# A change to a kernel

A Trainium2 kernel in raw Bass. Each change is traced through the code before it is run; then its result is given, and at the end why.

## The inputs

The reference program's inputs, by name, type and shape:

~~~text
x: float32 [32, 128, 128]
ctx_1024: float32 [32, 128, 128]
L0_xattn_Wq: float32 [128, 128]
L0_xattn_Wk: float32 [128, 128]
L0_xattn_Wv: float32 [128, 128]
L0_xattn_Wo: float32 [128, 128]
L0_ffn_norm_weight: float32 [128]
L0_ffn_router_w: float32 [8, 128]
L0_ffn_sw1: float32 [128, 512]
L0_ffn_sb1: float32 [512]
L0_ffn_sw2: float32 [512, 128]
L0_ffn_sb2: float32 [128]
L0_ffn_ew1: float32 [8, 128, 512]
L0_ffn_eb1: float32 [8, 512]
L0_ffn_ew2: float32 [8, 512, 128]
L0_ffn_eb2: float32 [8, 128]
L1_xattn_w_q: float32 [128, 128]
L1_xattn_w_k: float32 [128, 128]
L1_xattn_w_v: float32 [128, 128]
L1_xattn_w_o: float32 [128, 128]
L1_ffn_Wg: float32 [8, 128]
L1_ffn_ln_scale: float32 [8, 128]
L1_ffn_ln_bias: float32 [8, 128]
L1_ffn_W1: float32 [8, 128, 32]
L1_ffn_b1: float32 [8, 32]
L1_ffn_W2: float32 [8, 32, 128]
L1_ffn_b2: float32 [8, 128]
~~~

## The kernel

This version passes the check below. Parts that the changes do not touch are left out, as marked.

~~~python
from contextlib import ExitStack
import numpy as np
import concourse.bass as bass
from concourse import mybir
P = 128
B = 32
H, D = 16, 8
BLK = 8
GB = 4
G = B // GB
GT = GB * P
E0, HID = 8, 512
# ... lines 13 to 17 left out
YG = 8
# ... lines 19 to 28 left out
CHUNK = 4
HALF = B // 2
HBLK = (2 * HALF * P + E0 * (P - 1)) // P
HCHUNK = -(-HBLK // CHUNK)
HSLOT = HCHUNK * CHUNK
NBLK, NCHUNK, NSLOT = 2 * HBLK, 2 * HCHUNK, 2 * HSLOT
CHUNKS_IN = 3
CHUNKS_OUT = 2
# ... lines 37 to 45 left out
def wait(eng, sem, value):
    if not (isinstance(value, int) and value <= 0):
        eng.wait_ge(sem, value)
def slot_of(k):
    return k // HBLK * HSLOT + k % HBLK
def chunk_blocks(c):
    first = c // HCHUNK * HBLK
    return first + CHUNK * (c % HCHUNK), first + min(CHUNK * (c % HCHUNK + 1), HBLK)
class Stage:
    pass
class Kernel:
# ... lines 57 to 62 left out
    def sem(self, name):
        self.open_sems.append(self.nc.alloc_semaphore(name=name))
        return self.open_sems[-1]
# ... lines 66 to 69 left out
    def sems(self, prefix, names):
        return {n: self.sem(f"{prefix}_{n}") for n in names.split()}
    def build(self):
        nc = self.nc
        with self.ctx:
# ... lines 75 to 88 left out
            self.slots = self.sb("slots", [P, B, 2], U32)
            self.gates = self.sb("gates", [P, B, 2])
            self.zeros = self.sb("zeros", [P, P])
            self.xs = nc.dram_tensor("xs", (NSLOT * P, P), F32)
            self.ys = nc.dram_tensor("ys", (NBLK * P, P), F32)
# ... lines 94 to 104 left out
    def consts(self):
# ... lines 106 to 108 left out
        with nc.Block() as block:
            @block.gpsimd
            def _(pool):
# ... lines 112 to 122 left out
                nc.gpsimd.memset(self.slots[:], 0).then_inc(done, 1)
# ... lines 124 to 130 left out
                                channel_multiplier=1).then_inc(done, 1)
    def transpose_in(self, pe, bank, src, **kw):
        for j in range(GB):
            last = self.nc.tensor.transpose(self.psum[:, bank, j * P:(j + 1) * P], src[:, j * P:(j + 1) * P],
                                            self.ident[:])
        return last
    def attention(self, l):
        nc, ps = self.nc, self.psum
        rope = l == 0
        s = self.sems(f"a{l}", """w_in stats mv veps rstd xn xn_tr c_tr xT cT mm_q mm_k v_mm
            t1_q t2_q rot_q t1_k t2_k rot_k high_q high_k rest_q rest_k mid_q mid_k low_q low_k v_out
            zeroed head_rows head_cols p1 negmax nm_zero split_high split nm_tr nm_out
            p2 exps v_zero v_st pv u_out u_tr den y y_tr yT o_mm x_add routed0 routed""")
        x_in = [self.sem(f"a{l}_x_in{g}") for g in range(G)]
        c_in = [self.sem(f"a{l}_c_in{r}") for r in range(2)]
        stacked = [self.sem(f"a{l}_stacked{r}") for r in range(SLOTS)]
        gathered = [self.sem(f"a{l}_gathered{r}") for r in range(YG)]
        cleared = [self.sem(f"a{l}_cleared{r}") for r in range(SLOTS)]
        C_AT, V_AT, K_AT, Q_AT, X_AT = (-4, -1, -2, 0, -2) if rope else (-4, -1, -3, 2, 1)
# ... lines 150 to 156 stand in the diff
                return local.enter_context(nc.sbuf_tensor(f"a{l}_{name}", shape, dtype))
            v_all = sb("v", [P, B, P])
            parts = [sb(f"{n}_parts", [P, 2, 3, GT], BF16) for n in "qk"]
            q_stack = sb("q_stack", [P, SLOTS, BLK * GT], BF16)
            k_stack = sb("k_stack", [P, 2, SLOTS, BLK * GT], BF16)
            bn = sb("bn", [P, 2, GB, 6])
            mv = sb("mv", [P, 2, GB, 2])
            veps = sb("veps", [P, 2, GB])
            rstd = sb("rstd", [P, 2, GB])
            negmax = sb("negmax", [P, 2, 2, BLK])
            nm_cols = sb("nm_cols", [P, 2, P], BF16)
            nm_parts = nm_cols[:, :, STACK_ROWS:P].rearrange("p r (a n b) -> p r a n b", a=2, n=2)
            v_st = sb("v_st", [P, 2, 2 * V_HALF])
            v_par = v_st[:].rearrange("p r (n x) -> p r n x", n=2)[:, :, :, 0:BLK * V_COLS]
            v_heads = v_par.rearrange("p r n (m c) -> p r n m c", c=V_COLS)
            u = sb("u", [P, 2, P])
            rden = sb("rden", [P, BLK, 2])
            y = sb("y", [P, P])
            yT = sb("yT", [P, P])
            yg = sb("yg", [P, YG, 2, P]) if l == 1 else None
# ... lines 177 to 199 left out
            with nc.Block() as block:
                @block.sync
                def _(sp):
                    def load_c(g):
                        wait(sp, s["c_tr"], g - 1)
                        sp.dma_start(four(self.c_in[:, g % 2]), self.ins["ctx"][:, bass.ts(g, GB)],
# ... lines 206 to 215 left out
                    if l == 0:
                        for g in range(1, G):
                            sp.dma_start(self.x[:, bass.ts(g, GB)], self.ins["x"][:, bass.ts(g, GB)],
# ... lines 219 to 238 left out
                            load_c(g + 2)
                        if g == 0:
                            sp.wait_ge(s["zeroed"], 3)
                            for slot in range(1, SLOTS):
                                sp.dma_start(k_stack[STACK_ROWS:P, :, slot], k_stack[STACK_ROWS:P, :, 0],
                                             ).then_inc(s["head_cols"], 16)
                        for w in (1, 0):
                            for part in range(3):
                                stack(g, w, part)
                    if l == 1:
                        self.ffn1_store(sp)
                @block.gpsimd
                def _(pool):
                    if l == 0:
                        for part in range(2):
                            self.make_head_rows(pool, s["head_rows"], part)
                    nc.gpsimd.memset(nm_cols[:], 0.0).then_inc(s["nm_zero"], 1)
                    nc.gpsimd.memset(v_st[:], 0.0).then_inc(s["v_zero"], 1)
                    pool.wait_ge(s["v_zero"], 1)
                    pool.wait_ge(s["nm_zero"], 1)
# ... lines 259 to 265 stand in the diff
                                                    ).then_inc(gathered[b % YG], 16)
                    def inverse_std(g):
                        pool.wait_ge(s["mv"], GB * (g + 1))
                        nc.gpsimd.tensor_scalar(veps[:, g % 2], mv[:, g % 2, :, 1], EPS_LN, None, ALU.add).then_inc(s["veps"], 1)
                        pool.wait_ge(s["veps"], g + 1)
                        wait(pool, s["xn"], 2 * (g - 1))
                        nc.gpsimd.tensor_tensor(rstd[:, g % 2], veps[:, g % 2], self.half[:, 0:GB], ALU.pow).then_inc(s["rstd"], 1)
                    def rotate(w, g):
                        n = qk[w]
                        pool.wait_ge(s["t1_" + n], g + 1)
                        pool.wait_ge(s["t2_" + n], g + 1)
                        nc.gpsimd.tensor_tensor(rot[w][:], rot[w][:], t2[w][:], ALU.add).then_inc(s["rot_" + n], 1)
                    def remainder(w, g):
                        n = qk[w]
                        pool.wait_ge(s["high_" + n], g + 1)
                        wait(pool, s["low_" + n], g)
                        nc.gpsimd.tensor_tensor(rest[w][:], rot[w][:], parts[w][:, g % 2, 0], ALU.subtract,
                                                ).then_inc(s["rest_" + n], 1)
                    def low(w, g):
                        n = qk[w]
# ... lines 286 to 299 left out
                        wait(pool, s["nm_tr"], b - 1)
                        nc.gpsimd.tensor_copy(nm_parts[:, r, :, 0], negmax[:, r]).then_inc(s["split_high"], 1)
                        pool.wait_ge(s["split_high"], b + 1)
                        nc.gpsimd.tensor_tensor(nm_parts[:, r, :, 1], negmax[:, r], nm_parts[:, r, :, 0],
                                                ALU.subtract).then_inc(s["split"], 1)
                    for t in range(FIRST, B + 2):
                        if 0 <= t - 1 < B:
                            split(t - 1)
                        if 0 <= t - 2 < B:
                            values(t - 2)
                        for w, offset in ((1, K_AT), (0, Q_AT)):
                            g = at(t, offset + 1)
                            if rope and g is not None:
                                rotate(w, g)
                            g = at(t, offset + HIGH_AT[w])
                            if rope and g is not None:
                                remainder(w, g)
                            g = at(t, offset + MID_AT[w])
                            if g is not None:
                                low(w, g)
# ... lines 320 to 326 stand in the diff
                    if l == 1:
                        self.ffn1_pool(pool)
                @block.scalar
                def _(act):
                    def copy_c(g):
                        act.wait_ge(s["c_tr"], g + 1)
                        wait(act, s["v_mm"], g - 1)
                        wait(act, s["mm_k"], (2 if rope else 1) * (g - 1))
                        nc.scalar.activation(self.cT[:, g % 2], ps[:, B_BANK], ACT.Copy).then_inc(s["cT"], 1)
                    def copy_x(g):
                        act.wait_ge(s["xn_tr"], g + 1)
                        wait(act, s["mm_q"], (2 if rope else 1) * (g - 1))
                        nc.scalar.activation(self.xT[:, g % 2], ps[:, B_BANK], ACT.Copy).then_inc(s["xT"], 1)
                    def copy_v(g):
                        act.wait_ge(s["v_mm"], g + 1)
                        nc.scalar.activation(v_all[:, bass.ts(g, GB)], four(ps[:, B_BANK]), ACT.Copy).then_inc(s["v_out"], 1)
                    def high(w, g):
                        n = qk[w]
                        act.wait_ge(s[("rot_" if rope else "mm_") + n], g + 1)
                        if g >= 2:
# ... lines 347 to 381 left out
                    for t in range(FIRST, B + 3):
# ... lines 383 to 400 left out
                                piece(g)
                        if 0 <= t - 3 < B:
                            copy_yT(t - 3)
                        n = NSLOT * GB // B
                        if l == 0 and t >= 0 and t % GB == 1 and t < B:
                            rows = self.xs[:].rearrange("(c p) d -> p c d", p=P)
                            act.dma_start(rows[:, bass.ts(t // GB, n)], self.zeros[:].unsqueeze(1).to_broadcast([P, n, P]),
                                          ).then_inc(self.cleared_rows, 16)
                        if l == 1 and t == 4:
                            self.ffn1_weights_act(act)
                    if l == 1:
                        self.ffn1_act(act, B_BANK, A_BANK, P1_BANK, PV_BANK)
                @block.vector
                def _(dve):
                    def head_columns(slot):
                        if l == 0:
                            dve.wait_ge(s["head_rows"], 3)
                        for par in range(2):
                            rows = k_stack[STACK_ROWS:P, par, slot].rearrange("p (b j t) -> p b j t", b=BLK, j=GB)
# ... lines 420 to 440 stand in the diff
                        wait(dve, s["xn"], 2 * (g - 1))
                        nc.vector.bn_aggr(mv[:, g % 2, j], bn[:, g % 2, j]).then_inc(s["mv"], 1)
                    def norm(g, half):
                        dve.wait_ge(s["mv"], GB * (g + 1))
                        dve.wait_ge(s["rstd"], g + 1)
                        wait(dve, s["xn_tr"], g)
                        for j in (2 * half, 2 * half + 1):
                            last = nc.vector.tensor_scalar(self.xn[:, j * P:(j + 1) * P], self.x[:, GB * g + j],
                                                           mv[:, g % 2, j, 0:1], rstd[:, g % 2, j:j + 1], ALU.subtract, ALU.mult)
                        last.then_inc(s["xn"], 1)
                    def rotate(w, g):
                        n = qk[w]
                        dve.wait_ge(s["mm_" + n], 2 * g + 1)
                        wait(dve, s["high_" + n], g)
                        wait(dve, s["rest_" + n], g)
                        nc.vector.tensor_tensor(four(rot[w][:]), four(ps[:, A_BANK]), cos4, ALU.mult,
                                                ).then_inc(s["t1_" + n], 1)
                    def rotate_swapped(w, g):
                        n = qk[w]
                        dve.wait_ge(s["mm_" + n], 2 * g + 2)
                        wait(dve, s["rot_" + n], g)
                        nc.vector.tensor_tensor(four(t2[w][:]), four(ps[:, A_BANK]), sin4, ALU.mult,
# ... lines 463 to 476 left out
                    def add_x(b):
                        dve.wait_ge(s["o_mm"], b + 1)
                        nc.vector.tensor_tensor(self.x[:, b], ps[:, TAIL_BANK, 2 * P:3 * P], self.x[:, b], ALU.add,
                                                ).then_inc(s["x_add"], 1)
                    def normalise(b):
# ... lines 482 to 485 left out
                        nc.vector.tensor_tensor(y_heads, sums[:, :, :, 0:D], rden[:].unsqueeze(3).to_broadcast([P, BLK, 2, D]),
                                                ALU.mult).then_inc(s["y"], 1)
# ... lines 488 to 532 left out
                def _(pe):
# ... lines 534 to 556 left out
                    def product_v(g):
                        pe.wait_ge(s["cT"], g + 1)
                        for j in range(GB):
                            last = nc.tensor.matmul(ps[:, B_BANK, bass.ts(j, P)], self.cT[:, g % 2, bass.ts(j, P)], w_v,
# ... lines 561 to 576 left out
                    def p2(b, half):
                        pe.wait_ge(s["nm_out"], b + 1)
                        wait(pe, s["exps"], 2 * b + half)
                        for par in range(2):
                            for j in range(4):
                                blk = 4 * half + j
                                last = nc.tensor.matmul(ps[:, P2_BANK + par, bass.ts(j, P)],
                                                        k_cols(b, blk, P, par), q_cols(b, blk, P), start=True, stop=True)
                        last.then_inc(s["p2"], 1)
                    def pv(b, half):
# ... lines 587 to 592 left out
                        for par in range(2):
                            for j in range(4):
                                c0 = (V_HALF - D - 1) * par + V_COLS * (4 * half + j)
                                last = nc.tensor.matmul(ps[32 * j:32 * j + V_COLS, PV_BANK, bass.ts(half, P)],
# ... lines 597 to 607 left out
                    def transpose_u(b):
# ... lines 609 to 612 left out
                        for n in range(2):
                            last = nc.tensor.transpose(ps[:, TAIL_BANK, bass.ts(n, P)], u[:, n], self.ident[:])
# ... lines 615 to 618 left out
                    for t in range(FIRST, B + 4):
                        if t == -12:
                            pe.wait_ge(s["w_in"], 32 if rope else 16)
                        if t < 0:
                            for n in range(WARM):
                                nc.tensor.matmul(ps[:, TAIL_BANK, bass.ts(n % GB, P)], self.ident16[:], self.ident16[:],
# ... lines 625 to 654 left out
                                for back in range(1, GB):
                                    b_free(t - back)
                                piece(g)
                        if 0 <= t - 3 < B:
                            transpose_u(t - 3)
                        if 0 <= t - 2 < B:
                            p2(t - 2, 1)
                        if 0 <= t < B:
                            p1(t, 2)
                            p1(t, 3)
                        if 0 <= t - 2 < B:
                            pv(t - 2, 0)
                        if 0 <= t - 3 < B:
                            transpose_y(t - 3)
                    if l == 1:
                        self.ffn1_pe(pe, s, B_BANK, A_BANK, P1_BANK, P2_BANK, PV_BANK, TAIL_BANK)
    def ffn0(self):
        nc, ps = self.nc, self.psum
        s = self.sems("f0", """small_in b2_rows sel tri iota b1_tr b2_tr b1_out b2_out b_hi b_rest b_mid b_low rows_zero
# ... lines 674 to 680 stand in the diff
        UP_BANK, OUT_BANK, T_BANK, XT_BANK, PFX_BANK = 0, 4, 5, 6, 7
        U_BANKS, H_BANKS, X_BANKS, A_BANKS = (0, 1), (2, 3), (5, 6), (4, 7)
        XT_BANKS = (5, 4, 5, 4) + (XT_BANK,) * (G // 2)
        LOGIT_COL = 2 * E0 * HALF
        SH = E0
        W1_HI, W1_LO, W2 = 0, HID, 2 * HID
        xn = self.x_norm
        xT, outT = self.temp[:, 0:2], self.temp[:, 2]
        with ExitStack() as local:
            def sb(name, shape, dtype=F32):
                return local.enter_context(nc.sbuf_tensor(f"f0_{name}", shape, dtype))
            b1 = sb("b1", [P, NE * HB])
            b2 = sb("b2", [NE, P])
            rw = sb("rw", [P, E0])
            nw = sb("nw", [P, 1])
            b2s = sb("b2s", [P, 1])
            b_src = sb("b_src", [NE * HB + NE, P])
            b_rest = sb("b_rest", [NE * HB + NE, P])
            b_parts = sb("b_parts", [NE * HB + NE, 3, P], BF16)
# ... lines 700 to 714 left out
            left = spare[:, 0:E0 * HALF].rearrange("p (b e) -> p b e", e=E0)
            eq = spare[:, E0 * HALF:2 * E0 * HALF].rearrange("p (b e) -> p b e", e=E0)
            m0 = sb("m0", [P, B, E0])
            m1 = sb("m1", [P, B, E0])
            mask = sb("mask", [P, 2, E0, HALF], BF16)
# ... lines 720 to 723 left out
            run = spare[:, 2 * E0 * HALF:3 * E0 * HALF]
            pos = self.temp[:, 3, 0:E0 * HALF]
            small = sb("small", [P, 10, E0])
            slotf = sb("slotf", [P, B, 2])
            after = sb("after", [1, HSLOT, E0 - 1], BF16)
            blockf = sb("blockf", [1, HSLOT])
            block_of = sb("block_of", [1, NSLOT], U32)
            w_in = sb("w_in", [P, 2, 2, HID])
            ws_hi, ws_lo = (sb(f"ws_{n}", [P, 2, HID], F32R) for n in ("hi", "lo"))
            w = sb("w", [P, E0, 4 * HID], F32R)
            x_hi, x_lo = (sb(f"x_{n}", [P, G, GT], F32R) for n in ("hi", "lo"))
            h_hi, h_lo = (sb(f"h_{n}", [P, HB, GT], F32R) for n in ("hi", "lo"))
            hid = sb("hid", [P, HB, GT])
            chunks = xn[:, 0:CHUNKS_IN * CHUNK]
            y_out = hid[:, 2:4].rearrange("p r (c n) -> p (r c) n", n=P)
            xs_rows = self.xs[:].rearrange("(c p) d -> p c d", p=P)
            ys_rows = self.ys[:].rearrange("(c p) d -> p c d", p=P)
            def w_halves(e, k, lo):
                if e == SH:
                    return (ws_lo if lo else ws_hi)[:, k]
                if k == 0:
                    return w[:, e, lo * HID:(lo + 1) * HID]
                return w[:, e, W2:].rearrange("p (b h n) -> p h b n", b=HB, h=2)[:, lo]
            def w_raw(slot, e, k):
                if k == 1 and e != SH:
                    return w_in[:, slot, k].rearrange("p (b n) -> p b n", b=HB)
# ... lines 750 to 755 stand in the diff
                    for dst, name in ((b1[:], "f0_b1"), (b2[:], "f0_b2"), (rw[:], "f0_rw"), (nw[:], "f0_nw")):
                        sp.dma_start(dst, self.ins[name]).then_inc(s["small_in"], 16)
                    sp.dma_start(b_src[NE * HB:], self.ins["f0_b2"]).then_inc(s["b2_rows"], 16)
                    for n, e in enumerate(order):
                        if n >= 2:
                            sp.wait_ge(s["w_lo"], 2 * n - 2)
                        for k, name in enumerate(("f0_w1", "f0_w2")):
                            sp.dma_start(w_in[:, n % 2, k], self.ins[name][:, e]).then_inc(experts_in[n % 2], 16)
                        if n == 3:
                            sp.wait_ge(s["b_low"], 1)
                            sp.wait_ge(s["rows_zero"], 2)
                            for part in range(3):
                                sp.dma_start(b1_rows[part:part + 1].rearrange("o e n -> o (e n)"), b_parts[0:E0 * HB, part]
                                             ).then_inc(s["rows_in"], 16)
                                sp.dma_start(b2_rows[part:part + 1].rearrange("o e n -> o (e n)"), b_parts[NE * HB:NE * HB + E0, part]
                                             ).then_inc(s["rows_in"], 16)
                    def load(c):
                        first, end = chunk_blocks(c)
                        r = c % CHUNKS_IN * CHUNK
                        sp.dma_start(chunks[:, r:r + end - first], xs_rows[:, first:end]).then_inc(chunk_in[c % CHUNKS_IN], 16)
                    for c in range(NCHUNK):
                        if c % HCHUNK == 0:
                            sp.wait_ge(self.scattered[c // HCHUNK], 16 * 2 * HALF)
# ... lines 779 to 781 left out
                        if c + CHUNKS_IN < NCHUNK:
                            if (c + CHUNKS_IN) // HCHUNK == 1:
                                sp.wait_ge(self.scattered[1], 16 * 2 * HALF)
                            sp.wait_ge(s["bx_tr"], chunk_blocks(c)[1])
                            load(c + CHUNKS_IN)
                        first, end = chunk_blocks(c)
                        r = c % CHUNKS_OUT * CHUNK
                        sp.wait_ge(s["by"], end)
                        sp.dma_start(ys_rows[:, first:end], y_out[:, r:r + end - first]).then_inc(stored[c % CHUNKS_OUT], 16)
                    for r in range(CHUNKS_OUT):
                        sp.wait_ge(stored[r], 16 * len(range(r, NCHUNK, CHUNKS_OUT)))
                @block.gpsimd
                def _(pool):
# ... lines 795 to 802 left out
                    def scales(g):
                        pool.wait_ge(s["mv"], g + 1)
                        nc.gpsimd.tensor_scalar(veps[:, bass.ts(g, GB)], mv[:, bass.ts(g, GB), 1], 1.0 + EPS_RMS,
                                                EPS_LN * EPS_RMS, ALU.mult, ALU.add).then_inc(s["veps"], 1)
                        pool.wait_ge(s["veps"], g + 1)
                        nc.gpsimd.tensor_tensor(scale[:, bass.ts(g, GB)], veps[:, bass.ts(g, GB)], self.half[:, 0:GB],
                                                ALU.pow).then_inc(s["scale"], 1)
                    def x_low(g):
                        pool.wait_ge(s["x_hi"], g + 1)
                        nc.gpsimd.tensor_tensor(x_lo[:, g], xT[:, g % 2], x_hi[:, g], ALU.subtract,
                                                ).then_inc(s["x_lo"], 1)
                    def scatter(b):
                        h = b // HALF
                        pool.wait_ge(s["slot"], h + 1)
                        for n in range(2):
                            pool.indirect_dma_start(
                                self.xs[:], bass.IndirectOffsetOnAxis(self.slots[:, b, n:n + 1], 0), xn[:, b], None,
# ... lines 820 to 822 left out
                    for g in range(G // 2):
                        if g + 2 < G // 2:
                            scales(g + 2)
                        if g == 0:
                            pool.wait_ge(s["tri"], 2)
                            nc.gpsimd.affine_select(out=tri[:], in_=tri[:], compare_op=ALU.is_ge, fill=0.0, base=-1,
                                                    pattern=[[1, P]], channel_multiplier=-1).then_inc(s["tri"], 1)
                            pool.wait_ge(s["sel"], 1)
                            nc.gpsimd.affine_select(out=sel3[:], in_=sel3[:], compare_op=ALU.is_ge, fill=0.0, base=2,
                                                    pattern=[[0, P]], channel_multiplier=-1).then_inc(s["sel"], 1)
                            pool.wait_ge(s["iota"], 2)
                            nc.gpsimd.tensor_scalar(rev[:], iota_i[:], -1.0, float(E0), ALU.mult, ALU.add,
                                                    ).then_inc(s["iota"], 1)
                            nc.gpsimd.tensor_copy(starts[:], starts_i[:]).then_inc(s["iota"], 1)
                        x_low(g)
                    pool.wait_ge(self.cleared_rows, 16 * G)
                    pool.wait_ge(s["xn"], G // 2)
                    for b in range(HALF):
                        scatter(b)
                        g = G // 2 + (b - 2) // 3
                        if (b - 2) % 3 == 0 and b >= 2 and g < G:
                            scales(g)
                        g = G // 2 + (b - 6) // 3
                        if (b - 6) % 3 == 0 and b >= 6 and g < G:
                            x_low(g)
# ... lines 848 to 853 stand in the diff
                        act.wait_ge(s["xn_tr"], g + 1)
                        wait(act, s["logit_mm"], g - 1)
                        wait(act, s["x_lo"], g - 1)
                        nc.scalar.activation(xT[:, g % 2], ps[:, XT_BANKS[g]], ACT.Copy, scale=nw[:, 0:1]
                                             ).then_inc(s["xT"], 1)
                        act.wait_ge(s["xT"], g + 1)
                        nc.scalar.activation(x_hi[:, g], xT[:, g % 2], ACT.Copy).then_inc(s["x_hi"], 1)
                    def split_weights(n):
                        act.wait_ge(experts_in[n % 2], 32 * (n // 2 + 1))
                        for k in range(2):
                            nc.scalar.activation(w_halves(order[n], k, 0), w_raw(n % 2, order[n], k), ACT.Copy,
                                                 ).then_inc(s["w_hi"], 1)
                    def relu(g, hb):
                        act.wait_ge(s["up"], HB * g + hb + 1)
                        wait(act, s["h_lo"], HB * (g - 1) + hb + 1)
                        nc.scalar.activation(hid[:, hb], ps[:, UP_BANK + hb], ACT.Relu,
                                             bias=b1[:, HB * SH + hb:HB * SH + hb + 1]).then_inc(s["relu"], 1)
                    def high(g, hb):
                        act.wait_ge(s["relu"], HB * g + hb + 1)
# ... lines 873 to 884 left out
                    def probabilities(h):
                        act.wait_ge(s["logit_mm"], G // 2 * (h + 1))
                        c = LOGIT_COL + E0 * HALF * h
                        nc.scalar.activation(prob[:, tiles[h]].rearrange("p b e -> p (b e)"), ps[:, PFX_BANK, c:c + E0 * HALF],
# ... lines 889 to 911 left out
                    for k in range(NBLK + 2):
                        if k < NBLK:
                            act.wait_ge(s["bx_tr"], k + 1)
                            if k < 2:
                                act.wait_ge(s["up"], HB * G)
                            wait(act, s["bup"], k - 1)
                            nc.scalar.activation(x_hi[:, k % 2, 0:P], ps[:, X_BANKS[k % 2], 0:P], ACT.Copy,
                                                 scale=nw[:, 0:1]).then_inc(s["bx_hi"], 1)
                        if 0 <= k - 1 < NBLK:
                            n = k - 1
                            act.wait_ge(s["bup"], n + 1)
                            if n < 2:
                                act.wait_ge(s["h_lo"], HB * G)
                            wait(act, s["bh_tr"], n - 1)
                            nc.scalar.activation(hid[:, n % 2], ps[:, U_BANKS[n % 2]], ACT.Relu).then_inc(s["brelu"], 1)
                        if 0 <= k - 2 < NBLK:
                            n = k - 2
                            act.wait_ge(s["bh_tr"], n + 1)
                            if n < 2:
                                act.wait_ge(s["down"], HB * G)
                            wait(act, s["bdown"], n - 1)
                            nc.scalar.activation(h_hi[:, n % 2], ps[:, H_BANKS[n % 2]], ACT.Copy).then_inc(s["bh_hi"], 1)
                @block.vector
                def _(dve):
# ... lines 936 to 943 left out
                    def norm(g):
                        dve.wait_ge(s["mv"], g + 1)
                        dve.wait_ge(s["scale"], g + 1)
                        for j in range(GB):
                            b = GB * g + j
                            last = nc.vector.tensor_scalar(xn[:, b], self.x[:, b], mv[:, b, 0:1], scale[:, b:b + 1],
                                                           ALU.subtract, ALU.mult)
# ... lines 951 to 967 left out
                    rank = rev[:].unsqueeze(1).to_broadcast([P, HALF, E0])
                    def over_e(ap):
                        return ap.unsqueeze(2).to_broadcast([P, HALF, E0])
                    def pick(h, n, src, m):
# ... lines 972 to 976 left out
                        nc.vector.tensor_tensor(eq, eq, rank, ALU.mult).then_inc(s["rank"], 1)
# ... lines 978 to 982 left out
                    def route(h):
# ... lines 984 to 987 left out
                        nc.vector.scalar_tensor_tensor(left.rearrange("p b e -> p (b e)"),
                                                       m0[:, tiles[h]].rearrange("p b e -> p (b e)"), -2.0,
                                                       prob[:, tiles[h]].rearrange("p b e -> p (b e)"), ALU.mult, ALU.add,
# ... lines 991 to 994 left out
                        nc.vector.tensor_tensor(mask[:, h].rearrange("p e b -> p b e"), m0[:, tiles[h]], m1[:, tiles[h]], ALU.add,
                                                ).then_inc(s["mask"], 1)
                    def gates():
                        nc.vector.scalar_tensor_tensor(total[:], top[:, 0], EPS_TOP, top[:, 1], ALU.add, ALU.add,
# ... lines 999 to 1002 left out
                        for n in range(2):
                            nc.vector.tensor_tensor(self.gates[:, :, n], top[:, n], rtot[:], ALU.mult,
# ... lines 1005 to 1007 left out
                    def places(h):
                        n = E0 * HALF
                        small0, pos0 = 9 * h, 7 * h
                        dve.wait_ge(s["prefix"], h + 1)
                        nc.vector.tensor_tensor_scan(run, ps[:, PFX_BANK, n:2 * n], self.zero[:].to_broadcast([P, n]), 0.0,
                                                     ALU.add, ALU.add).then_inc(s["scan"], 1)
# ... lines 1014 to 1016 left out
                        nc.vector.tensor_copy(cnt_end, by_e[:, :, HALF - 1]).then_inc(s["small"], 1)
# ... lines 1018 to 1023 left out
                        nc.vector.tensor_scalar(q, cnt, 1.0 / P, 0.5 - 1.0 / 256.0, ALU.mult, ALU.add,
                                                ).then_inc(s["small"], 1)
                        dve.wait_ge(s["small"], small0 + 4)
                        nc.vector.tensor_scalar(r, q, BIG, None, ALU.add).then_inc(s["small"], 1)
                        dve.wait_ge(s["small"], small0 + 5)
                        nc.vector.tensor_scalar(blocks, r, BIG, float(P), ALU.subtract, ALU.mult).then_inc(s["small"], 1)
                        dve.wait_ge(s["small"], small0 + 6)
                        nc.vector.tensor_tensor_scan(inc, blocks, self.zero[:].to_broadcast([P, E0]), 0.0, ALU.add,
                                                     ALU.add).then_inc(s["small"], 1)
                        dve.wait_ge(s["small"], small0 + 7)
                        nc.vector.scalar_tensor_tensor(base, inc, float(h * HBLK * P), blocks, ALU.add, ALU.subtract,
# ... lines 1035 to 1038 left out
                        nc.vector.tensor_tensor(pos, ps[:, PFX_BANK, 0:n], pos, ALU.add).then_inc(s["pos"], 1)
# ... lines 1040 to 1042 left out
                        nc.vector.tensor_tensor(pos_e, pos_e, off.unsqueeze(2).to_broadcast([P, E0, HALF]), ALU.add,
# ... lines 1044 to 1046 left out
                        for k, (m, tmp) in enumerate(((m0, eq), (m1, left))):
                            nc.vector.tensor_tensor(tmp, m[:, tiles[h]], pos_b, ALU.mult).then_inc(s["pos"], 1)
                        for k, tmp in enumerate((eq, left)):
                            dve.wait_ge(s["pos"], pos0 + 4 + k)
                            nc.vector.tensor_reduce(slotf[:, tiles[h], k], tmp, AX, ALU.add).then_inc(s["pos"], 1)
                        dve.wait_ge(s["pos"], pos0 + 7)
                        nc.vector.tensor_copy(self.slots[:, tiles[h]], slotf[:, tiles[h]]).then_inc(s["slot"], 1)
                    def block_experts(h):
# ... lines 1055 to 1058 left out
                        nc.vector.tensor_reduce(blockf[:], after[:], AX, ALU.add).then_inc(s["block_of"], 1)
# ... lines 1060 to 1067 left out
                    def accumulate(g):
                        dve.wait_ge(s["out_tr"], g + 1)
                        nc.vector.tensor_tensor(self.x[:, bass.ts(g, GB)],
                                                ps[:, T_BANK].rearrange("p (j n) -> p j n", j=GB),
                                                self.x[:, bass.ts(g, GB)], ALU.add).then_inc(s["acc"], 1)
# ... lines 1073 to 1079 left out
                    route(0)
                    statistics(4)
                    places(0)
                    block_experts(0)
                    for g in range(G):
                        lows(g)
                        split_weights(g + 1)
                        if g < G // 2:
                            if g < 3:
                                statistics(5 + g)
                            norm(4 + g)
                        if g == 0:
                            split_biases()
                        if g == 4:
                            route(1)
                        if g == 5:
                            places(1)
                            block_experts(1)
                            gates()
                        if g > 1:
# ... lines 1100 to 1106 stand in the diff
                            nc.vector.scalar_tensor_tensor(x_lo[:, k % 2, 0:P], ps[:, X_BANKS[k % 2], 0:P], nw[:, 0:1],
                                                           x_hi[:, k % 2, 0:P].bitcast(F32), ALU.mult, ALU.subtract,
                                                           ).then_inc(s["bx_lo"], 1)
                        if 0 <= k - 2 < NBLK:
                            n = k - 2
                            dve.wait_ge(s["bh_hi"], n + 1)
                            wait(dve, s["bdown"], n - 1)
                            nc.vector.tensor_tensor(h_lo[:, n % 2], ps[:, H_BANKS[n % 2]], h_hi[:, n % 2], ALU.subtract,
                                                    ).then_inc(s["bh_lo"], 1)
                        if 0 <= k - 3 < NBLK:
                            n = k - 3
                            c = slot_of(n) // CHUNK
                            dve.wait_ge(s["bdown"], n + 1)
                            wait(dve, stored[c % CHUNKS_OUT], 16 * (c // CHUNKS_OUT))
                            nc.vector.tensor_reduce(y_out[:, slot_of(n) % (CHUNK * CHUNKS_OUT)],
                                                    ps[:, A_BANKS[n % 2], 0:2 * P].rearrange("p (h n) -> p n h", h=2),
                                                    AX, ALU.add).then_inc(s["by"], 1)
                @block.tensor
                def _(pe):
                    def transposes(g):
                        pe.wait_ge(s["xn"], g + 1)
                        wait(pe, s["xT"], g - 1 if g <= G // 2 else g)
                        for j in range(GB):
                            last = nc.tensor.transpose(ps[:, XT_BANKS[g], bass.ts(j, P)], xn[:, GB * g + j],
                                                       self.ident[:])
                        last.then_inc(s["xn_tr"], 1)
                    def logits(g):
# ... lines 1134 to 1139 left out
                        for j in range(GB):
                            c = LOGIT_COL + (GB * g + j) * E0
                            last = nc.tensor.matmul(ps[:, PFX_BANK, c:c + E0],
                                                    xT[:, g % 2, bass.ts(j, P)], rw[:], start=True, stop=True)
# ... lines 1144 to 1150 left out
                    def up(g):
                        pe.wait_ge(s["x_lo"], g + 1)
                        pe.wait_ge(s["w_lo"], 1)
                        for hb in range(HB):
                            wait(pe, s["relu"], HB * (g - 1) + hb + 1)
                            exact(ps[:, UP_BANK + hb], ws_hi[:, 0, bass.ts(hb, P)], ws_lo[:, 0, bass.ts(hb, P)],
                                  x_hi[:, g], x_lo[:, g], True, True).then_inc(s["up"], 1)
                    def down(g):
                        pe.wait_ge(s["w_lo"], 2)
                        wait(pe, s["out_copy"], g)
                        for hb in range(HB):
                            pe.wait_ge(s["h_lo"], HB * g + hb + 1)
                            exact(ps[:, OUT_BANK], ws_hi[:, 1, bass.ts(hb, P)], ws_lo[:, 1, bass.ts(hb, P)], h_hi[:, hb],
                                  h_lo[:, hb], hb == 0, hb == HB - 1).then_inc(s["down"], 1)
                    def transpose_out(g):
                        pe.wait_ge(s["out_copy"], g + 1)
                        wait(pe, s["acc"], g)
                        for j in range(GB):
                            last = nc.tensor.transpose(ps[:, T_BANK, bass.ts(j, P)], outT[:, bass.ts(j, P)], self.ident[:])
                        last.then_inc(s["out_tr"], 1)
                    def prefix(h):
# ... lines 1172 to 1174 left out
                        n = E0 * HALF
# ... lines 1176 to 1205 left out
                    def block_transpose(k):
# ... lines 1207 to 1212 left out
                        wait(pe, s["bx_lo"], k - 1)
                        nc.tensor.transpose(ps[:, X_BANKS[k % 2], 0:P], chunks[:, slot % (CHUNK * CHUNKS_IN)], self.ident[:],
                                            ).then_inc(s["bx_tr"], 1)
                    def block_up(k):
                        slot = slot_of(k)
                        if k == HBLK:
# ... lines 1219 to 1221 left out
                        wait(pe, s["brelu"], k - 1)
                        nc.tensor.matmul(bank, sel3[:], b1_rows[:, e], start=True, stop=False)
                        pe.wait_ge(s["bx_hi"], k + 1)
                        nc.tensor.matmul(bank, x_hi[:, k % 2, 0:P], w[:, e, W1_HI:W1_HI + HID], start=False, stop=False)
                        nc.tensor.matmul(bank, x_hi[:, k % 2, 0:P], w[:, e, W1_LO:W1_LO + HID], start=False, stop=False)
                        pe.wait_ge(s["bx_lo"], k + 1)
                        nc.tensor.matmul(bank, x_lo[:, k % 2, 0:P], w[:, e, W1_HI:W1_HI + HID], start=False, stop=True,
                                         ).then_inc(s["bup"], 1)
                    def hidden_transpose(k):
                        pe.wait_ge(s["brelu"], k + 1)
                        wait(pe, s["bh_lo"], k - 1)
                        for hb in range(HB):
                            last = nc.tensor.transpose(ps[:, H_BANKS[k % 2], bass.ts(hb, P)],
                                                       hid[:, k % 2, bass.ts(hb, P)], self.ident[:])
                        last.then_inc(s["bh_tr"], 1)
                    def block_down(k):
                        e = experts.pop(k)
                        bank = ps[:, A_BANKS[k % 2]]
                        pe.wait_ge(s["bh_hi"], k + 1)
                        wait(pe, s["by"], k - 1)
                        for hb in range(HB):
                            c = W2 + 2 * P * hb
                            nc.tensor.matmul(bank[:, 0:2 * P], h_hi[:, k % 2, bass.ts(hb, P)], w[:, e, c:c + 2 * P],
                                             start=hb == 0, stop=False)
                        nc.tensor.matmul(bank[:, 0:P], sel3[:], b2_rows[:, e], start=False, stop=False)
                        pe.wait_ge(s["bh_lo"], k + 1)
                        for hb in range(HB):
                            c = W2 + 2 * P * hb
                            last = nc.tensor.matmul(bank[:, 0:P], h_lo[:, k % 2, bass.ts(hb, P)], w[:, e, c:c + P],
                                                    start=False, stop=hb == HB - 1)
                        last.then_inc(s["bdown"], 1)
# ... lines 1253 to 1265 left out
    def ffn1_buffers(self, sb):
# ... lines 1267 to 1269 left out
        f.out_dma = [self.sem(f"f1_out_dma{r}") for r in range(2)]
# ... lines 1271 to 1305 left out
    def ffn1_store(self, sp):
        f = self.f1
        for g in range(G):
            sp.wait_ge(f.s["out"], g + 1)
            sp.dma_start(self.out[:, bass.ts(g, GB)], self.x[:, bass.ts(g, GB)]).then_inc(f.out_dma[g % 2], 16)
        for r in range(2):
            sp.wait_ge(f.out_dma[r], 16 * G // 2)
    def ffn1_weights_pool(self, pool):
        nc, f = self.nc, self.f1
        pool.wait_ge(f.s["w_in"], 16 * 8)
        nc.gpsimd.tensor_scalar(f.rank[:], self.iota8[:], -1.0, float(E1), ALU.mult, ALU.add).then_inc(f.s["ranked"], 1)
# ... lines 1317 to 1320 left out
    def ffn1_weights_dve(self, dve, bank):
# ... lines 1322 to 1324 left out
        for e in range(E1):
            last = nc.vector.tensor_scalar(f.w1s[:, e], f.w1[:, e], f.lns[:, e:e + 1], None, ALU.mult)
# ... lines 1327 to 1330 left out
        nc.vector.tensor_tensor(f.b1e[:], ps[:, bank, 0:NB1], f.b1[:], ALU.add).then_inc(f.s["bias"], 1)
# ... lines 1332 to 1349 left out
    def ffn1_pool(self, pool):
        nc, f = self.nc, self.f1
        for g in range(G):
            pool.wait_ge(f.s["mv"], g + 1)
            nc.gpsimd.tensor_scalar(f.veps[:, g % 2], f.mv[:, g % 2, :, 1], 1.0 + EPS_LN, EPS_LN * EPS_LN,
                                    ALU.mult, ALU.add).then_inc(f.s["veps"], 1)
# ... lines 1356 to 1390 left out
    def ffn1_norms(self, dve, x_add):
# ... lines 1392 to 1403 left out
        def norm(g):
# ... lines 1405 to 1407 left out
            for j in range(GB):
                last = nc.vector.tensor_scalar(f.xh[:, g % 2, bass.ts(j, P)], self.x[:, GB * g + j],
                                               f.mv[:, g % 2, j, 0:1], f.rstd[:, g % 2, j:j + 1], ALU.subtract, ALU.mult)
            last.then_inc(f.s["xh"], 1)
        return statistics, norm
    def ffn1_dve(self, dve, x_add, GATE_BANK, SPREAD_BANK, BACK_BANK):
# ... lines 1414 to 1416 left out
        def route(g):
# ... lines 1418 to 1423 left out
            nc.vector.tensor_tensor(f.eq[:], f.eq[:], f.rank[:].unsqueeze(1).to_broadcast([P, GB, E1]), ALU.mult,
# ... lines 1425 to 1432 left out
        def gated(g):
# ... lines 1434 to 1436 left out
            for blk in range(NB1):
                nc.vector.tensor_tensor(f.hm[:, blk], f.hg[:, g % 2, blk], ps[:, SPREAD_BANK + blk], ALU.mult,
                                        ).then_inc(f.s["hm"], 1)
        def add_x(g):
            dve.wait_ge(f.s["back"], g + 1)
            nc.vector.tensor_tensor(self.x[:, bass.ts(g, GB)], ps[:, BACK_BANK].rearrange("p (j n) -> p j n", j=GB),
                                    self.x[:, bass.ts(g, GB)], ALU.add).then_inc(f.s["out"], 1)
# ... lines 1444 to 1455 left out
    def ffn1_pe(self, pe, a, XT_BANK, GATE_BANK, UP_BANK, SPREAD_BANK, DOWN_BANK, BACK_BANK):
# ... lines 1457 to 1464 left out
        def logits(g):
# ... lines 1466 to 1470 left out
            for j in range(GB):
                last = nc.tensor.matmul(ps[:, GATE_BANK, j * E1:(j + 1) * E1], f.xT[:, g % 2, bass.ts(j, P)], f.wg[:],
# ... lines 1473 to 1488 left out
        def spread(g):
# ... lines 1490 to 1494 left out
            for blk in range(NB1):
                last = nc.tensor.matmul(ps[:, SPREAD_BANK + blk], f.expand_rows[:, bass.ts(blk, P)], f.maskT[:],
# ... lines 1497 to 1582 left out
~~~

## The check

Each version is built for the chip and then run in the instruction-level simulator with its race detector on. The run must end, and the outputs must be finite and agree with the reference within bounds. A version can fail by a data race, a semaphore race, a deadlock, NaN or inf, wrong values, a read of memory that it has not written, or a refusal by the build. The simulator fills memory that was never written with NaN and refuses most reads of bytes that still belong to an earlier tile. The race detector takes semaphore waits and drains, with what follows from them, as order. Queue order serves between TensorE's matmuls and transposes, except in the row-tile case below; on another engine it does not order a compute instruction's write after an earlier compute instruction's read, whatever the distance. It also counts as data races, when nothing orders them, two engines on one PSUM bank and 32-partition quadrant, reads included; two matmuls from different row tiles of one tiling mode into one bank and quadrant; and two Pool instructions in which different Q7 cores both read or both write the same 16 partitions, the cores being counted from each operand's start partition. A wait on an engine's compute instruction covers its earlier compute instructions. Most reads of SBUF or PSUM bytes last written under another tensor's name are refused, padding included.

## Change 1, to the kernel above

~~~diff
--- before.py
+++ after.py
@@ -150,7 +150,7 @@
         STAT_AT, NORM_AT = (-9, -4) if rope else (-6, -1)
         HIGH_AT = (2, 2) if rope else (0, 0)
         MID_AT = (3, 3) if rope else (1, 3)
-        GATHER = 16
+        GATHER = 20
         FIRST = -17
         with ExitStack() as local:
             def sb(name, shape, dtype=F32):
@@ -259,7 +259,7 @@
                     for r in range(2):
                         nc.gpsimd.memset(v_heads[:, r, :, :, D:D + 1], 1.0).then_inc(s["v_st"], 1)
                     def gather(b):
-                        wait(pool, s["routed"], b - YG + 1)
+                        wait(pool, s["routed"], b - HALF - YG + 1)
                         for n in range(2):
                             pool.indirect_dma_start(yg[:, b % YG, n], None, self.ys[:],
                                                     bass.IndirectOffsetOnAxis(self.slots[:, b, n:n + 1], 0),
@@ -320,7 +320,7 @@
                         g = at(t, STAT_AT + 3)
                         if g is not None:
                             inverse_std(g)
-                        if l == 1 and 0 <= t + GATHER < B:
+                        if l == 1 and HALF <= t + GATHER < B:
                             gather(t + GATHER)
                         if l == 1 and t == 0:
                             self.ffn1_weights_pool(pool)
@@ -420,21 +420,21 @@
                             nc.vector.tensor_copy(rows, self.head_rows[STACK_ROWS:P, par].unsqueeze(2).to_broadcast(
                                 [P - STACK_ROWS, BLK, GB, P])).then_inc(s["zeroed"], 1)
                     def routed(b):
-                        dve.wait_ge(gathered[b % YG], 32 * (b // YG + 1))
+                        dve.wait_ge(gathered[b % YG], 32 * ((b - HALF) // YG + 1))
                         nc.vector.scalar_tensor_tensor(self.x[:, b], yg[:, b % YG, 0], self.gates[:, b, 0:1],
                                                        self.x[:, b], ALU.mult, ALU.add).then_inc(s["routed0"], 1)
                     def routed_second(b):
-                        dve.wait_ge(s["routed0"], b + 1)
+                        dve.wait_ge(s["routed0"], b - HALF + 1)
                         nc.vector.scalar_tensor_tensor(self.x[:, b], yg[:, b % YG, 1], self.gates[:, b, 1:2],
                                                        self.x[:, b], ALU.mult, ALU.add).then_inc(s["routed"], 1)
                     def statistics(g, j):
                         b = GB * g + j
                         if l == 0:
                             dve.wait_ge(x_in[g], 16)
-                        else:
+                        elif b >= HALF:
                             routed(b)
                             routed_second(b)
-                            dve.wait_ge(s["routed"], b + 1)
+                            dve.wait_ge(s["routed"], b - HALF + 1)
                         nc.vector.bn_stats(bn[:, g % 2, j], self.x[:, b]).then_inc(s["stats"], 1)
                         dve.wait_ge(s["stats"], b + 1)
                         wait(dve, s["rstd"], g - 1)
@@ -674,7 +674,8 @@
             rows_in w_hi w_lo stats mv veps scale xn xn_tr xT x_hi x_lo logit_mm prob
             top eq rank best m0 left m1 mask total rtot prefix scan small pos slot block_of
             up relu h_hi h_lo down out_copy out_tr acc
-            bx_tr bx_hi bx_lo bup brelu bh_tr bh_hi bh_lo bdown by""")
+            bx_tr bx_hi bx_lo bup brelu bh_tr bh_hi bh_lo bdown by add0 add1""")
+        gathered = [self.sem(f"f0_gathered{g}") for g in range(G // 2)]
         chunk_in = [self.sem(f"f0_chunk_in{r}") for r in range(CHUNKS_IN)]
         stored = [self.sem(f"f0_stored{r}") for r in range(CHUNKS_OUT)]
         experts_in = [self.sem(f"f0_experts_in{r}") for r in range(2)]
@@ -750,6 +751,7 @@
                 return w_in[:, slot, k]
             order = (SH,) + tuple(range(E0))
             tiles = [slice(HALF * h, HALF * (h + 1)) for h in range(2)]
+            yg = [t[:, 2:2 + G // 2].bitcast(F32).rearrange("p g (j n) -> p (g j) n", n=P) for t in (x_hi, x_lo)]
             with nc.Block() as block:
                 @block.sync
                 def _(sp):
@@ -848,6 +850,14 @@
                     pool.wait_ge(s["xn"], G)
                     for b in range(HALF, B):
                         scatter(b)
+                    pool.wait_ge(s["by"], 1)
+                    for r in range(CHUNKS_OUT):
+                        pool.wait_ge(stored[r], 16 * len(range(r, HCHUNK, CHUNKS_OUT)))
+                    for b in range(HALF):
+                        for n in range(2):
+                            pool.indirect_dma_start(yg[n][:, b], None, self.ys[0:HBLK * P],
+                                                    bass.IndirectOffsetOnAxis(self.slots[:, b, n:n + 1], 0),
+                                                    ).then_inc(gathered[b // GB], 16)
                 @block.scalar
                 def _(act):
                     def copy_xT(g):
@@ -1100,7 +1110,21 @@
                             accumulate(g - 2)
                     accumulate(G - 2)
                     accumulate(G - 1)
+                    def add_first(b):
+                        dve.wait_ge(gathered[b // GB], 16 * 2 * GB)
+                        nc.vector.scalar_tensor_tensor(self.x[:, b], yg[0][:, b], self.gates[:, b, 0:1],
+                                                       self.x[:, b], ALU.mult, ALU.add).then_inc(s["add0"], 1)
+                    def add_second(b):
+                        dve.wait_ge(s["add0"], b + 1)
+                        nc.vector.scalar_tensor_tensor(self.x[:, b], yg[1][:, b], self.gates[:, b, 1:2],
+                                                       self.x[:, b], ALU.mult, ALU.add).then_inc(s["add1"], 1)
+                    ADD_AT = [HBLK + 14 + 3 * b // 2 for b in range(HALF)]
                     for k in range(NBLK + 3):
+                        for b in range(HALF):
+                            if k == ADD_AT[b]:
+                                add_first(b)
+                            if k == ADD_AT[b] + 1:
+                                add_second(b)
                         if k < NBLK:
                             dve.wait_ge(s["bx_hi"], k + 1)
                             wait(dve, s["bup"], k - 1)
~~~

### Trace

1. The diff, hunk by hunk.
 - `GATHER` goes from 16 to 20 in `attention`.
 - `gather(b)` waits `routed` at `b - HALF - YG + 1`; it touches the 8-slot `yg` and `routed`.
 - The Pool loop gathers only for `HALF <= t + GATHER < B`.
 - `routed`, `routed_second` and `statistics` rebase their counts by HALF; for l == 1 only tiles 16..31 are routed in attention.
 - `ffn0` gains semaphores `add0`, `add1` and four `gathered`.
 - `yg` in `ffn0` is a view of groups 2..5 of `x_hi` and `x_lo`.
 - Pool in `ffn0` gains waits on `by` and `stored`, then 32 indirect DMAs from `ys[0:HBLK * P]`.
 - DVE in `ffn0` gains `add_first`/`add_second` at `ADD_AT`.

2. Constants. HBLK = (4096 + 1016) // 128 = 39, HCHUNK = 10, HSLOT = 40, NBLK = 78, NCHUNK = 20, G = 8, GT = 512.

3. `ffn0` view. `t[:, 2:2 + G // 2]` is [128, 4, 512], which rearranges to [128, 16, 128] in F32. `yg[n][:, b]` is a 128x128 fp32 target, and `ys` is F32, so the DMA needs no cast. Could a matmul still read these bytes? `up(g)` reads `x_hi[:, g]` and `x_lo[:, g]` for all g. Pool waits `by` at 1; that follows `bdown` 1, which follows `bx_hi` 1, and ScalarE issues that only after `act.wait_ge(s["up"], HB * G)`. The block loop uses groups 0 and 1 only (`x_hi[:, k % 2, 0:P]`). The reuse is ordered.

4. `stored` counts. Chunks 0..9 split five and five, so each wait is for 80. Could chunk 10 fill the count on `stored[0]` before chunk 8 lands? DVE writes chunk 10's `y_out` only after `wait(dve, stored[c % CHUNKS_OUT], 16 * (c // CHUNKS_OUT))`, which is 80 for c = 10, and SP stores it only after `by`. The count cannot be mixed. Chunk 9 covers blocks 36..38, so rows 0..4991 are all written. Half 0's slots start from `float(h * HBLK * P)` = 0, inside the slice. Stores of chunk 10 onward begin at row 4992, disjoint from it.

5. `gathered` in `ffn0`. Each group receives 4 tiles x 2 DMAs x 16 = 128; the wait is `16 * 2 * GB` = 128, the full count, so the Trainium skill's DMA page, where only the full increment means the data has landed, is satisfied.

6. `ADD_AT`: 53 + 3b//2 gives 53, 54, 56, 57, ... 75; second adds end at k = 76, below 81. At k = 54, b = 0 runs its second add and b = 1 its first; `add0` rises in b order, so `dve.wait_ge(s["add0"], b + 1)` matches. Does k = 53 block the work that fills the gather? `by(38)` is issued at k = 41, and SP's store of chunk 9 needs `bx_tr` at 39, `by` at 39 and `scattered[1]`, all earlier. No cycle.

7. Order on `self.x` and `self.gates`. `accumulate(0..3)` wrote x[:, 0:16] on DVE. `transpose_out(7)` waits `acc` at 7, and `accumulate(7)` waits `out_tr` at 8, so DVE has an order after `accumulate(6)` and everything before it, `gates()` at g == 5 included. The new operands are SBUF tensors with all partitions from 0 and a [P, 1] scalar, legal on VectorE. `self.slots` for half 0 was covered by `scatter`'s wait on `slot`. The `ffn0` part closes.

8. Attention counts, l = 1. Tiles 16..31 map to slots 0..7 twice. `routed(16)` waits `gathered[0]` at 32, `routed(24)` at 64; `routed_second(16)` waits `routed0` at 1. The final `dve.wait_ge(s["routed"], b - HALF + 1)` gives 1..16. Counts agree. Slot reuse: `gather(24)` waits `routed` at 24 - 16 - 8 + 1 = 1, i.e. tile 16 consumed. The slot is safe; the question is when that happens.

9. Schedule of the gathers. `t + 20` in 16..31 means t = -4..11. Trips t = -4..3 issue tiles 16..23 with wait values -7..0, which `wait` skips. At t = 4 Pool reaches `gather(24)` with `routed >= 1` and stops until DVE has run `routed_second(16)`.

10. When does DVE run tile 16? `STAT_AT` is -6 for l = 1, and Pool calls `inverse_std(g)` at `at(t, STAT_AT + 3)`, so group g's four statistics fall at t = 4g - 6 .. 4g - 3, tile b at t = b - 6. The calling lines are left out; the constants give this reading. `statistics(4, 0)`, holding `routed(16)`, is at t = 10. Pool at trip 4 is therefore waiting for DVE's trip 10.

11. Can DVE get from trip 4 to trip 10 with Pool stopped? `NORM_AT` is -1, so `norm(2, 0)` is at t = 7. It has `dve.wait_ge(s["rstd"], g + 1)`, i.e. `rstd >= 3`. That third increment is from `inverse_std(2)`, at t = 8 - 6 + 3 = 5 on Pool. Pool has issued only `inverse_std(0)` (t = -3) and `inverse_std(1)` (t = 1), so `rstd` stays at 2. DVE stops at trip 7, before trip 10.

12. A second path to the same stop: Pool at trip 4 has issued `split(3)` and `values(2)`; `split(4)` and `values(3)` are in trip 5. PE runs `pv(t - 2, 0)`, so tile 3's product and its normalisation, which DVE needs before trip 10, wait on Pool's trip 5 (the wait inside `pv` is left out). The argument does not need this one.

13. Does the same reading let the earlier version through? There `gather(b)` at t = b - 16 waits for tile b - 8, at DVE trip b - 14: two trips ahead. For b = 16, Pool at t = 0 waits for DVE trip 2; `norm(1)` at trip 3 is not in the way, since `statistics(2, 0)` precedes it. For b = 20, Pool at t = 4 needs DVE trip 6, and `norm(2)` at trip 7 lies beyond it. So two trips fit the reading. Now the lead is six trips: `gather(b)` at b - 20 against DVE at b - 14, with `norm(2)` inside the span.

14. Could another engine free it? Only `routed_second` increments `routed`, on DVE; only `inverse_std` increments `rstd`, on Pool. Both queues are in order: the Trainium skill's TensorE page calls VectorE strict FIFO and GPSIMD strict FIFO per Q7, and the block code issues in program order. Nothing else raises either semaphore.

15. Weighing. The new `ffn0` accesses are ordered and counted. The single fault is in attention l = 1: Pool at t = 4 in `gather(24)` waits for `routed` from DVE's t = 10, while DVE at t = 7 in `norm(2)` waits for `rstd` from Pool's t = 5. It holds on every schedule, given that the omitted DVE loop follows `STAT_AT` and `NORM_AT`. The forecast is a deadlock.

Verdict before the run: it deadlocks (chance of passing: 6 in 100).

### Result

The version passed the check. It also gave the right result on a Trainium2 chip.

## Why change 1 passed

A near version failed with a data race:

~~~text
RaceCondition: Single-core race (core 0)
WRITE(f0_x_hi) without proper synchronization with prior op READ(f0_x_hi) which is DVE instruction #709, but this WRITE is only synchronized with DVE instructions through #705. The current op is SDMA packets on SWDGE queue 0 (qPoolDynamic) engines 0,1,2,3,4,5,6,7,8,9,10,11,12,13,14,15 (#64 on engine 0).
[cut]
~~~

From that version to this one:

~~~diff
--- before.py
+++ after.py
@@ -752,5 +752,5 @@
             order = (SH,) + tuple(range(E0))
             tiles = [slice(HALF * h, HALF * (h + 1)) for h in range(2)]
-            yg = [t[:, 1:1 + G // 2].bitcast(F32).rearrange("p g (j n) -> p (g j) n", n=P) for t in (x_hi, x_lo)]
+            yg = [t[:, 2:2 + G // 2].bitcast(F32).rearrange("p g (j n) -> p (g j) n", n=P) for t in (x_hi, x_lo)]
             with nc.Block() as block:
                 @block.sync
@@ -856,5 +856,5 @@
                     for b in range(HALF):
                         for n in range(2):
-                            pool.indirect_dma_start(yg[n][:, b], None, self.ys[:],
+                            pool.indirect_dma_start(yg[n][:, b], None, self.ys[0:HBLK * P],
                                                     bass.IndirectOffsetOnAxis(self.slots[:, b, n:n + 1], 0),
                                                     ).then_inc(gathered[b // GB], 16)
~~~

The likeliest place to break was the reuse of `x_hi` and `x_lo` as gather buffers while the block loop still runs. That loop writes and reads `x_hi[:, k % 2, 0:P]`, that is groups 0 and 1, for all 78 blocks. The slice `t[:, 2:2 + G // 2]` takes groups 2 to 5. Their last users are the shared-expert products, and `pool.wait_ge(s["by"], 1)` lies behind those through `bdown`, `bx_hi` and ScalarE's `act.wait_ge(s["up"], HB * G)`.

The near version began the slice at 1. Its message names an SWDGE write of `f0_x_hi` against a read by DVE instruction #709, with order only through #705. The read is likely the `bx_lo` subtraction of an odd block. DVE issues `bx_lo`, `bh_lo`, `by` in each trip, so if #705 is `by` of block 38, #709 is `bx_lo` of block 43, which reads group 1. No wait of Pool reaches that block. The rule comes from the message: a write needs a synchronised order after the earlier read.

The attention side also holds: the printed constants put tile b's routing at t = b - 14, and `gather(b)` at t = b - 20 waits for tile b - 8, due at t = b - 22.

The trace in hindsight. Step 10 went wrong. It took "group g's four statistics fall at t = 4g - 6 .. 4g - 3", although the body of `at` is left out. Printed lines contradict that reading. `FIRST = -17` equals -9 - 8 for layer 0's `STAT_AT`, and `if t == -12:` with the `w_in` wait equals -4 - 8 for `C_AT`. Also `Q_AT` is 2 for l = 1, while `p1(t, 2)` consumes block t, so a group's q cannot come at 4g + 2. Every offset therefore runs eight trips earlier.

Tile 16 is then routed at t = 2, before Pool's `gather(24)` at t = 4. `inverse_std(2)` falls at t = -3 and `norm(2)` at t = -1. The stop in steps 9 to 11, the path in step 12, the two-trip lead in step 13, and the conclusions of steps 14 and 15 all fall with it. The single-producer facts in step 14 stand. Steps 2 to 8 recount correctly, and step 3 did close the real risk.

To carry over. When a pipelined gather is moved by some trips, calibrate the schedule's offsets against printed anchors such as the first trip and a consumer's trip before claiming a cycle. When a buffer is reused in a running loop, check which slots the later trips still touch.
